# Second graph-attention layer (attention1): moving the per-head scale-and-add epilogue from VectorE to GpSimd, and redistributing the own tiles over the chunks

A Trainium2 kernel in raw Bass, reviewed for correctness before it was run.

## The reference

~~~python
import numpy as np
import jax
import jax.numpy as jnp
def _softmax(x, axis=-1):
    return jax.nn.softmax(x, axis=axis)
def _gelu(x):
    return jax.nn.gelu(x, approximate=True)
def _silu(x):
    return jax.nn.silu(x)
def _sigmoid(x):
    return jax.nn.sigmoid(x)
def _layernorm(x, axis=-1, eps=1e-5):
    m = jnp.mean(x, axis=axis, keepdims=True)
    v = jnp.var(x, axis=axis, keepdims=True)
    return (x - m) / jnp.sqrt(v + eps)
def _scatter_add(tgt, idx, src, axis=0):
    return tgt.at[idx].add(src)
def _segment_sum(src, seg, n):
    return jax.ops.segment_sum(src, seg, n)
kernel_name = 'mk_adj_preln_d4_adj_512_a4b08d'
def setup_inputs(seed: int = 0):
    np.random.seed(seed)
    _w = jnp.asarray
    def _rec_inputs():
        import jax
        import jax.numpy as jnp
        _gk = jax.random.key(seed)
        x = -0.0005207 + 1.001 * jax.random.normal(jax.random.fold_in(_gk, 1), (2708, 512), jnp.float32)
        _w = (1.0 + jnp.arange(2708, dtype=jnp.float32)) ** -0.5
        _w = _w / _w.mean()
        _pij = jnp.clip(0.0014771 * _w[:, None] * _w[None, :], 0.0, 1.0)
        _a = jax.random.uniform(jax.random.fold_in(_gk, 2), (2708, 2708)) < _pij
        _af = _a.astype(jnp.float32)
        adj = _af
        return x, adj
    x, adj = _rec_inputs()
    def _L0_gnn_setup():
        import jax, jax.numpy as jnp
        import numpy as np
        ALPHA = 0.2
        NEG_INF = -1000000000000.0
        key = jax.random.key(seed)
        k1, k2, k3, k4, k5 = jax.random.split(key, 5)
        N, F = (4096, 512)
        inp = jax.random.normal(k1, (N, F), dtype=jnp.float32)
        adj = jax.random.randint(k2, (N, N), 0, 2).astype(jnp.float32)
        W = jax.random.normal(k3, (F, F), dtype=jnp.float32) * (1.414 / np.sqrt(F))
        a = jax.random.normal(k4, (2 * F, 1), dtype=jnp.float32) * 0.05
        wtrans = jax.random.normal(k5, (2 * F, F), dtype=jnp.float32) * (1.414 / np.sqrt(1.5 * F))
        return {'inp': inp, 'adj': adj, 'W': W, 'a': a, 'wtrans': wtrans}
    _L0_gnn_all = _L0_gnn_setup()
    _L0_gnn_in = {k: v for k, v in _L0_gnn_all.items() if k in ('W', 'a', 'wtrans', )}
    del _L0_gnn_all
    def _L1_gnn_setup():
        import jax, jax.numpy as jnp
        import numpy as np
        N, IN_DIM, OUT_DIM, NHEAD = (4096, 512, 64, 8)
        LK_ALPHA = 0.2
        EPS = 1e-06
        NEG_FILL = -32768.0
        key = jax.random.key(seed)
        kx, kw, ka1, ka2, kg = jax.random.split(key, 5)
        x = jax.random.normal(kx, (N, IN_DIM), dtype=jnp.float32)
        lim_w = 1.414 * np.sqrt(6.0 / (IN_DIM + OUT_DIM * NHEAD))
        W = jax.random.uniform(kw, (IN_DIM, OUT_DIM * NHEAD), minval=-lim_w, maxval=lim_w, dtype=jnp.float32)
        lim_a = 1.414 * np.sqrt(6.0 / (OUT_DIM + NHEAD))
        a1 = jax.random.uniform(ka1, (OUT_DIM, NHEAD), minval=-lim_a, maxval=lim_a, dtype=jnp.float32)
        a2 = jax.random.uniform(ka2, (OUT_DIM, NHEAD), minval=-lim_a, maxval=lim_a, dtype=jnp.float32)
        adj = (jax.random.uniform(kg, (N, N)) < 0.05).astype(jnp.float32)
        adj = jnp.maximum(adj, jnp.eye(N, dtype=jnp.float32))
        graph = adj
        mask = adj.astype(bool)
        a_ln = jnp.ones((OUT_DIM,), dtype=jnp.float32)
        b_ln = jnp.zeros((OUT_DIM,), dtype=jnp.float32)
        return {'x': x, 'graph': graph, 'mask': mask, 'W': W, 'a1': a1, 'a2': a2, 'a_ln': a_ln, 'b_ln': b_ln}
    _L1_gnn_all = _L1_gnn_setup()
    _L1_gnn_in = {k: v for k, v in _L1_gnn_all.items() if k in ('W', 'a1', 'a2', 'a_ln', 'b_ln', )}
    del _L1_gnn_all
    def _L2_gnn_setup():
        import jax, jax.numpy as jnp
        import numpy as np
        KAPPA = -1.0
        EPS = 1e-10
        N, D_IN, D_OUT = (8192, 512, 512)
        def _artan_k(x):
            sc = np.sqrt(-KAPPA)
            return jnp.arctanh(jnp.clip(sc * x, -1.0 + 1e-07, 1.0 - 1e-07)) / sc
        def _tan_k(x):
            sc = np.sqrt(-KAPPA)
            return jnp.tanh(sc * x) / sc
        def _clamp_abs(x, eps=EPS):
            return jnp.where(x >= 0, 1.0, -1.0) * jnp.maximum(jnp.abs(x), eps)
        def _norm(x):
            return jnp.sqrt(jnp.maximum(jnp.sum(x * x, axis=-1, keepdims=True), EPS * EPS))
        def mobius_matvec(W, x):
            x_norm = _norm(x)
            mx = x @ W
            mx_norm = _norm(mx)
            res = _tan_k(mx_norm / x_norm * _artan_k(x_norm)) * (mx / mx_norm)
            return jnp.where(mx_norm <= EPS, 0.0, res)
        def mobius_scalar_mul(r, x):
            x_norm = _norm(x)
            return _tan_k(r * _artan_k(x_norm)) * (x / x_norm)
        def weighted_midpoint_lincomb(A, X):
            gamma = jnp.maximum(2.0 / (1.0 + KAPPA * jnp.sum(X * X, axis=-1, keepdims=True)), 1e-15)
            denom = _clamp_abs(A @ (gamma - 1.0))
            nom = A @ (gamma * X)
            two_mean = nom / denom
            sq = jnp.sum(two_mean * two_mean, axis=-1, keepdims=True)
            a_mean = two_mean / (1.0 + jnp.sqrt(jnp.maximum(1.0 + KAPPA * sq, EPS)))
            alpha = jnp.sum(A, axis=-1, keepdims=True)
            return mobius_scalar_mul(alpha, a_mean)
        def logmap0(x):
            xn = _norm(x)
            return _artan_k(xn) * x / xn
        def expmap0(u):
            un = _norm(u)
            return _tan_k(un) * u / un
        key = jax.random.key(seed)
        k1, k2, k3 = jax.random.split(key, 3)
        X = jax.random.normal(k1, (N, D_IN), dtype=jnp.float32) * 0.001
        A_hat = jax.random.uniform(k2, (N, N), dtype=jnp.float32) / N
        W = jax.random.normal(k3, (D_IN, D_OUT), dtype=jnp.float32) * 0.01
        return {'X': X, 'A_hat': A_hat, 'W': W}
    _L2_gnn_all = _L2_gnn_setup()
    _L2_gnn_in = {k: v for k, v in _L2_gnn_all.items() if k in ('W', )}
    del _L2_gnn_all
    def _L3_gnn_setup():
        import jax, jax.numpy as jnp
        import numpy as np
        N = 8192
        D_IN = 512
        D_OUT = 512
        NEG_BIG = -9000000000000000.0
        key = jax.random.key(seed)
        kx, ka, kw, kb, kn, ke = jax.random.split(key, 6)
        x = jax.random.normal(kx, (N, D_IN), dtype=jnp.float32)
        adj = (jax.random.uniform(ka, (N, N)) > 0.9).astype(jnp.float32)
        stdv = 1.0 / np.sqrt(D_OUT)
        weight = jax.random.uniform(kw, (D_IN, D_OUT), minval=-stdv, maxval=stdv, dtype=jnp.float32)
        bias = jax.random.uniform(kb, (D_OUT,), minval=-stdv, maxval=stdv, dtype=jnp.float32)
        node_w = jax.random.uniform(kn, (D_IN, 1), minval=-1.0, maxval=1.0, dtype=jnp.float32)
        stdv_e = 1.0 / np.sqrt(D_IN)
        edge_w = jax.random.uniform(ke, (D_IN, D_IN), minval=-stdv_e, maxval=stdv_e, dtype=jnp.float32)
        return {'x': x, 'adj': adj, 'weight': weight, 'bias': bias, 'node_w': node_w, 'edge_w': edge_w}
    _L3_gnn_all = _L3_gnn_setup()
    _L3_gnn_in = {k: v for k, v in _L3_gnn_all.items() if k in ('weight', 'bias', 'node_w', 'edge_w', )}
    del _L3_gnn_all
    return {
        "x": x,
        "adj": adj,
        "L0_gnn_W": _L0_gnn_in["W"],
        "L0_gnn_a": _L0_gnn_in["a"],
        "L0_gnn_wtrans": _L0_gnn_in["wtrans"],
        "L1_gnn_W": _L1_gnn_in["W"],
        "L1_gnn_a1": _L1_gnn_in["a1"],
        "L1_gnn_a2": _L1_gnn_in["a2"],
        "L1_gnn_a_ln": _L1_gnn_in["a_ln"],
        "L1_gnn_b_ln": _L1_gnn_in["b_ln"],
        "L2_gnn_W": _L2_gnn_in["W"],
        "L3_gnn_weight": _L3_gnn_in["weight"],
        "L3_gnn_bias": _L3_gnn_in["bias"],
        "L3_gnn_node_w": _L3_gnn_in["node_w"],
        "L3_gnn_edge_w": _L3_gnn_in["edge_w"],
    }
def reference(x, adj, L0_gnn_W, L0_gnn_a, L0_gnn_wtrans, L1_gnn_W, L1_gnn_a1, L1_gnn_a2, L1_gnn_a_ln, L1_gnn_b_ln, L2_gnn_W, L3_gnn_weight, L3_gnn_bias, L3_gnn_node_w, L3_gnn_edge_w):
    import jax
    import jax.numpy as jnp
    def _L0_gnn_ref(inp, adj, W, a, wtrans):
        import jax, jax.numpy as jnp
        import numpy as np
        ALPHA = 0.2
        NEG_INF = -1000000000000.0
        F_out = W.shape[1]
        h = inp @ W
        Wh1 = h @ a[:F_out, :]
        Wh2 = h @ a[F_out:, :]
        e = jax.nn.leaky_relu(Wh1 + Wh2.T, ALPHA)
        mask = adj > 0
        attention = jax.nn.softmax(jnp.where(mask, e, NEG_INF), axis=1)
        negative_attention = -jax.nn.softmax(jnp.where(mask, -e, NEG_INF), axis=1)
        h_prime = attention @ inp
        h_prime_negative = negative_attention @ inp
        h_prime_double = jnp.concatenate([h_prime, h_prime_negative], axis=1)
        new_h_prime = h_prime_double @ wtrans
        return jax.nn.elu(new_h_prime)
    def _L1_gnn_ref(x, graph, mask, W, a1, a2, a_ln, b_ln):
        import jax, jax.numpy as jnp
        import numpy as np
        N, IN_DIM, OUT_DIM, NHEAD = (4096, 512, 64, 8)
        LK_ALPHA = 0.2
        EPS = 1e-06
        NEG_FILL = -32768.0
        n = x.shape[0]
        nX = (x @ W).reshape(n, NHEAD, OUT_DIM).transpose(1, 0, 2)
        mean = nX.mean(-1, keepdims=True)
        std = jnp.std(nX, axis=-1, ddof=1, keepdims=True)
        nX = a_ln * (nX - mean) / (std + EPS) + b_ln
        at1 = jnp.einsum('kno,ok->kn', nX, a1)[:, :, None]
        at2 = jnp.einsum('kno,ok->kn', nX, a2)[:, :, None]
        kg = at1 + at2.transpose(0, 2, 1)
        kg = jax.nn.leaky_relu(kg, negative_slope=LK_ALPHA)
        kg = kg * graph[None, :, :]
        mg = jnp.where(mask[None, :, :], kg, NEG_FILL)
        attention = jax.nn.softmax(mg, axis=-1)
        y = attention @ nX + nX
        y = y.transpose(1, 0, 2).reshape(n, NHEAD * OUT_DIM)
        return jax.nn.elu(y)
    def _L2_gnn_ref(X, A_hat, W):
        import jax, jax.numpy as jnp
        import numpy as np
        KAPPA = -1.0
        EPS = 1e-10
        N, D_IN, D_OUT = (8192, 512, 512)
        def _artan_k(x):
            sc = np.sqrt(-KAPPA)
            return jnp.arctanh(jnp.clip(sc * x, -1.0 + 1e-07, 1.0 - 1e-07)) / sc
        def _tan_k(x):
            sc = np.sqrt(-KAPPA)
            return jnp.tanh(sc * x) / sc
        def _clamp_abs(x, eps=EPS):
            return jnp.where(x >= 0, 1.0, -1.0) * jnp.maximum(jnp.abs(x), eps)
        def _norm(x):
            return jnp.sqrt(jnp.maximum(jnp.sum(x * x, axis=-1, keepdims=True), EPS * EPS))
        def mobius_matvec(W, x):
            x_norm = _norm(x)
            mx = x @ W
            mx_norm = _norm(mx)
            res = _tan_k(mx_norm / x_norm * _artan_k(x_norm)) * (mx / mx_norm)
            return jnp.where(mx_norm <= EPS, 0.0, res)
        def mobius_scalar_mul(r, x):
            x_norm = _norm(x)
            return _tan_k(r * _artan_k(x_norm)) * (x / x_norm)
        def weighted_midpoint_lincomb(A, X):
            gamma = jnp.maximum(2.0 / (1.0 + KAPPA * jnp.sum(X * X, axis=-1, keepdims=True)), 1e-15)
            denom = _clamp_abs(A @ (gamma - 1.0))
            nom = A @ (gamma * X)
            two_mean = nom / denom
            sq = jnp.sum(two_mean * two_mean, axis=-1, keepdims=True)
            a_mean = two_mean / (1.0 + jnp.sqrt(jnp.maximum(1.0 + KAPPA * sq, EPS)))
            alpha = jnp.sum(A, axis=-1, keepdims=True)
            return mobius_scalar_mul(alpha, a_mean)
        def logmap0(x):
            xn = _norm(x)
            return _artan_k(xn) * x / xn
        def expmap0(u):
            un = _norm(u)
            return _tan_k(un) * u / un
        XW = mobius_matvec(W, X)
        AXW = weighted_midpoint_lincomb(A_hat, XW)
        return expmap0(jax.nn.relu(logmap0(AXW)))
    def _L3_gnn_ref(x, adj, weight, bias, node_w, edge_w):
        import jax, jax.numpy as jnp
        import numpy as np
        N = 8192
        D_IN = 512
        D_OUT = 512
        NEG_BIG = -9000000000000000.0
        node_att = jax.nn.softmax(x @ node_w, axis=0)
        h = x @ edge_w
        e = h @ h.T
        e = jnp.where(adj > 0, e, NEG_BIG)
        edge_att = jax.nn.softmax(e, axis=1)
        combined_att = node_att * edge_att
        support = x @ weight
        output = adj * combined_att @ support
        return output + bias
    h = jnp.maximum(_layernorm(x, axis=-1), 0.0)
    x = x + _L0_gnn_ref(h, adj, L0_gnn_W, L0_gnn_a, L0_gnn_wtrans)
    h = jnp.maximum(_layernorm(x, axis=-1), 0.0)
    x = x + _L1_gnn_ref(h, adj, adj, L1_gnn_W, L1_gnn_a1, L1_gnn_a2, L1_gnn_a_ln, L1_gnn_b_ln)
    h = jnp.maximum(_layernorm(x, axis=-1), 0.0)
    x = x + _L2_gnn_ref(h, adj, L2_gnn_W)
    h = jnp.maximum(_layernorm(x, axis=-1), 0.0)
    x = x + _L3_gnn_ref(h, adj, L3_gnn_weight, L3_gnn_bias, L3_gnn_node_w, L3_gnn_edge_w)
    return x
_drawn_inputs = setup_inputs
def setup_inputs(seed=0):
    import zlib
    import numpy as np
    out = dict(_drawn_inputs(seed))
    spreads = {'L1_gnn_a_ln': (1.0, 0.2), 'L1_gnn_b_ln': (0.0, 0.1)}
    factors = {'L2_gnn_W': 3.458,
     'L3_gnn_weight': 8.0,
     'L3_gnn_bias': 4.515,
     'L3_gnn_node_w': 8.0,
     'L3_gnn_edge_w': 8.0}
    for name, (base, spread) in spreads.items():
        noise = np.random.default_rng([zlib.crc32(name.encode()), seed]).standard_normal(out[name].shape)
        drawn = base * np.exp(spread * noise) if base else spread * noise
        out[name] = jnp.asarray(drawn.astype(out[name].dtype))
    for name, factor in factors.items():
        out[name] = (out[name] * factor).astype(out[name].dtype)
    return out
~~~

## The kernel before

This version passed the check below.

Parts that the change does not touch are left out, as marked.

~~~python
from contextlib import ExitStack
import concourse.bass as bass
from concourse import mybir
F32 = mybir.dt.float32
F16 = mybir.dt.float16
BF16 = mybir.dt.bfloat16
F8 = mybir.dt.float8e5
U32 = mybir.dt.uint32
ALU = mybir.AluOpType
ACT = mybir.ActivationFunctionType
AXX = mybir.AxisListType.X
RMAX = bass.bass_isa.ReduceOp.max
RADD = bass.bass_isa.ReduceOp.add
P = 128
N = 2708
T = -(-N // P)
NP = T * P
LAST = N - (T - 1) * P
D = 512
KC = D // P
H = 8
DH = D // H
IB = T // 2
BW = 2 * P
BIG = 1e30
CLAMP = 1e28
WS = 64.0
XMAX = 1.0 - 2.0 ** -23
ATMAX = 8.317766
CHUNKS = [(0, 2), (2, 4), (6, 6), (12, 6), (18, 4)]
def free(t):
    return t + 1
def done(t):
    return t + 3
def ds(start, size):
    return bass.ds(start, size)
def wait_count(eng, sem, count, gate):
    eng.wait_ge(sem, count)
    eng.sem_inc(gate, 1)
class Kit:
    def __init__(self, nc, stack, prefix):
        self.nc, self.stack, self.prefix, self.semaphores = nc, stack, prefix, []
    def sb(self, name, shape, dt=F32, side=None):
        return self.stack.enter_context(self.nc.sbuf_tensor(f"{self.prefix}_{name}", [P] + list(shape), dt, side=side))
    def ps(self, name, shape, dt=F32):
        return self.stack.enter_context(self.nc.psum_tensor(f"{self.prefix}_{name}", [P] + list(shape), dt))
    def sems(self, names):
        made = [self.nc.alloc_semaphore(f"{self.prefix}_{n}") for n in names.split()]
# ... lines 49 to 65 left out
def root(act, t, b, std, s):
    act.wait_ge(s["var"], t + 1)
    act.activation(std[:, b:b + 1], std[:, b:b + 1], ACT.Sqrt).then_inc(s["std"], 1)
def shift(dve, t, b, mv, std, rstd, nmr, h_ready, s, gate):
    if not isinstance(t, int) or t >= 2:
        wait_count(dve, h_ready, t - 1, gate)
# ... lines 72 to 203 left out
def prep0(nc, dram, keep):
    with ExitStack() as stack:
# ... lines 206 to 241 left out
        with nc.Block() as block:
            @block.sync
            def _(sp):
# ... lines 245 to 256 left out
                for n, name in enumerate(("a1", "a2")):
                    sp.dma_start(w[:, 0, n, :], dram[name].broadcast_to([P, D])).then_inc(a12_in, 16)
                sp.dma_start(aln, dram["aln"].broadcast_to([P, DH])).then_inc(a12_in, 16)
                sp.dma_start(bln, dram["bln"].broadcast_to([P, DH])).then_inc(a12_in, 16)
                def store_weights(k):
                    sp.wait_ge(w1_lo_made, k + 1)
# ... lines 263 to 370 left out
            def _(dve):
# ... lines 372 to 415 left out
                def dots(t, b):
                    dve.wait_ge(prod_done, done(t))
                    dve.tensor_scalar(uv[:, :, ds(t, 1)], small[:, b, 0:2].unsqueeze(2), 1 / WS, None, ALU.mult).then_inc(uv_done, 1)
                def low(t, b):
                    dve.wait_ge(z_hi_done, t + 1)
# ... lines 421 to 438 left out
def attention0(nc, dram, keep):
    with ExitStack() as stack:
        kit = Kit(nc, stack, "m0")
        HJ, UNITS, HN = T // 2, IB * T, NP // 2
        RR, RS, RE, RM, RP = 2, 3, 2, 3, 5
# ... lines 444 to 456 left out
        COPIES = (0, 32, 64)
# ... lines 458 to 474 left out
        DEN_AT, EVACUATE_AT, ISO_AT, PLUS_AT, FINISH_AT = 1, (2, 4), (15, 16), 18, 20
        O_AT, ELU_AT = (1, 3), 17
        MASK_AT, EXTREME_AT, SHIFTS_AT = (1, 3, 6, 9), (3, 5, 6, 8, 9, 10, 12, 13), 14
        x_blocks = lambda name: dram[name].rearrange("(i q p) d -> i p q d", q=2, p=P)
        js = lambda half: slice(half * HJ, (half + 1) * HJ)
        with nc.Block() as block:
            @block.sync
            def _(sp):
                def load_u(ib):
                    if ib >= 2:
                        sp.wait_ge(r_made, (ib - 1) * T)
                    src = dram["rows"][2 * ib:2 * ib + 2, :].rearrange("(o t) p -> o (t p)", o=1)
                    sp.dma_start(u_row[:, ib % 2, :], src.broadcast_to([P, BW])).then_inc(u_in[ib % 2], 16)
                def load_mask(ib, half):
                    if ib > 0:
# ... lines 490 to 500 left out
                def spread(ib):
# ... lines 502 to 506 left out
                    src = dram["part2"][ib:ib + 1, :]
                    sp.dma_start(g_row[:, ib % 2].rearrange("p s i -> p (s i)"), src.broadcast_to([P, 2 * BW])).then_inc(g_in[ib % 2], 16)
                def load_x(ib):
                    if ib > 0:
# ... lines 511 to 515 left out
                v = dram["rows"][T:2 * T, :].rearrange("(o t) p -> o (t p)", o=1)
                sp.dma_start(v_row[:], v.broadcast_to([P, NP])).then_inc(rows_in, 16)
                load_u(0)
                sp.wait_ge(rows_in, 16)
# ... lines 520 to 672 left out
            def _(dve):
# ... lines 674 to 684 left out
                def mask(m):
# ... lines 686 to 693 left out
                    dve.scalar_tensor_tensor(pm[:, m % RM], e[:, m % RE], 1.0,
                                             at32[:, half, part, :].unsqueeze(1).broadcast_to([P, 2, BW]), ALU.min, ALU.mult).then_inc(pm_made, 1)
                def low(m):
                    dve.wait_ge(hi_made, m + 1)
# ... lines 698 to 704 left out
                def denominator(ib):
                    dve.wait_ge(acc_made, 2 * ib + 1)
                    if ib > 0:
                        dve.wait_ge(o_made, 2 * ib)
                        dve.wait_ge(y_made, 2 * ib)
                    dve.scalar_tensor_tensor(den[:], iso[:, 2 * ib:2 * ib + 2].unsqueeze(2).broadcast_to([P, 2, 2]), float(N),
                                             rowsum[:, ib % 2, 0:4].rearrange("p (q s) -> p q s", s=2), ALU.mult, ALU.add).then_inc(den_made, 1)
                    dve.wait_ge(den_made, ib + 1)
                    dve.reciprocal(den[:], den[:]).then_inc(rden_made, 1)
                def evacuate(ib, q):
# ... lines 715 to 718 left out
                    if ib > 0:
                        dve.wait_ge(x_made, ib)
                    dve.scalar_tensor_tensor(y[:, q], acc[:, n % 3, 0], den[:, q, 0:1], o[:, q], ALU.mult, ALU.subtract).then_inc(y_made, 1)
                def isolated(ib, q):
                    dve.wait_ge(y_made, 2 * ib + q + 1)
                    dve.scalar_tensor_tensor(y[:, q], cd[:], iso[:, 2 * ib + q:2 * ib + q + 1], y[:, q], ALU.mult, ALU.add).then_inc(iso_made, 1)
                def plus(ib):
# ... lines 726 to 794 left out
                def spread_first():
                    wide = o[:, 0, :].rearrange("p (s q c) -> p s q c", s=2, q=2)
                    dve.wait_ge(ext_link, 6)
                    dve.tensor_copy(wide, g[:].unsqueeze(3).broadcast_to([P, 2, 2, P])).then_inc(wide_made, 1)
                    dve.wait_ge(turned, 1)
                    dve.tensor_copy(g_row[:, 0].rearrange("p s i -> p (s i)"), acc[:, 2, 0]).then_inc(g_first, 1)
# ... lines 801 to 843 left out
            def _(pe):
# ... lines 845 to 848 left out
                def products(ib, j, q):
                    m, n = ib * T + j, 2 * ib + q
                    if j == 0:
                        if n >= 3:
                            pe.wait_ge(y_made, n - 2)
                        if n == 2:
                            pe.wait_ge(g_first, 1)
# ... lines 856 to 893 left out
def prep1(nc, dram, keep):
    with ExitStack() as stack:
# ... lines 896 to 898 left out
        NX = D + 2 * H
# ... lines 900 to 902 left out
        CH = [(2, 2), (4, 2), (6, 6), (12, 6), (18, 4)]
# ... lines 904 to 927 left out
        with nc.Block() as block:
            @block.sync
            def _(sp):
# ... lines 931 to 940 left out
                sp.dma_start(valid[:], dram["valid"]).then_inc(v_in, 16)
                sp.dma_start(keep["aln"][:], dram["aln"].broadcast_to([P, DH])).then_inc(ln_in, 16)
                sp.dma_start(keep["bln"][:], dram["bln"].broadcast_to([P, DH])).then_inc(ln_in, 16)
                sp.dma_start(w2[:], dram["w2"].rearrange("(k p) n -> p k n", p=P)).then_inc(w2_in, 16)
                sp.wait_ge(iso_copied, 1)
                sp.dma_start(dram["isos"], isoT[0:T, :].bitcast(F16)).then_inc(iso_out, 16)
                def store(t, b):
                    sp.wait_ge(c_made, done(t))
                    sp.dma_start(dram["c1"].rearrange("(t p) d -> t p d", p=P)[ds(t, 1)].rearrange("o p d -> p (o d)"),
                                 c_out[:, b, :]).then_inc(c_stored[b], 16)
# ... lines 951 to 966 left out
            def _(act):
# ... lines 968 to 978 left out
                def finish(t, b):
                    act.wait_ge(prod_done, done(t))
                    act.wait_ge(c_stored[b], 8 * (t - b) + 16)
                    act.activation(c_out[:, b, :], main[:, b, :], ACT.Copy, scale=1 / WS).then_inc(c_made, 1)
                    act.activation(c[:, 0, ds(t, 1), 0:DH].rearrange("p o d -> p (o d)"), main[:, b, 0:DH], ACT.Copy, scale=1 / WS).then_inc(c_copied, 1)
                    act.wait_ge(ss_done, free(t))
# ... lines 985 to 1032 left out
            def _(dve):
# ... lines 1034 to 1074 left out
                for n in range(2):
                    then(dve.tensor_tensor(at[:, n * H:(n + 1) * H, :], at[:, n * H:(n + 1) * H, :], r[:], ALU.mult))
                then(dve.tensor_tensor(at[:], at[:], ab[:].unsqueeze(2).broadcast_to([P, 2 * H, T]), ALU.add))
                then(dve.tensor_tensor(r[:], r[:], valid[:].unsqueeze(1).broadcast_to([P, H, T]), ALU.mult))
                dve.tensor_reduce(gm[:], at[:, H:2 * H, :], AXX, ALU.max).then_inc(g_made, 1)
                dve.wait_ge(g_all, 1)
                g = gall[:].unsqueeze(2).broadcast_to([P, H, T])
                then(dve.tensor_tensor(nv[:], g, at[:, H:2 * H, :], ALU.subtract))
                then(dve.tensor_tensor(t1[:], at[:, 0:H, :], g, ALU.add))
# ... lines 1084 to 1090 left out
                dve.wait_ge(e_made, 3)
                here_too = valid[:].unsqueeze(1).broadcast_to([P, H, T])
                then(dve.scalar_tensor_tensor(d1[:], d1[:], YS * LS, here_too, ALU.mult, ALU.mult))
                then(dve.scalar_tensor_tensor(d2[:], d2[:], YS * LS, here_too, ALU.mult, ALU.mult))
                then(dve.memset(d2[ISO:ISO + 1, :, T - 1], YS * LS))
                then(dve.memset(nv[ISO:ISO + 1, :, T - 1], NEVER))
                dve.wait_ge(ln_in, 32)
                then(dve.tensor_scalar(keep["bln"][:], keep["bln"][:], 2.0, 1.0, ALU.mult, ALU.add))
                then(dve.tensor_tensor(keep["bln"][:], keep["bln"][:], keep["aln"][:], ALU.subtract))
        kit.close()
YS = 4096.0
STEEP = 2.0 ** 80
LS = 2048.0
ISO, NEVER = 96, 1e9
BLOCKS = [(0, 4), (4, 4), (8, 3)]
def first_h(x_all, t):
    return x_all[:, 4 + t, :]
def first_h(x_all, t):
    return x_all[:, 4 + t, :]
def attention1(nc, dram, keep):
    with ExitStack() as stack:
        kit = Kit(nc, stack, "m1")
        NB, CJ = len(BLOCKS), 4
        CH = [(j0, min(CJ, T - j0)) for j0 in range(0, T, CJ)]
        NC, ALL = len(CH), H * len(BLOCKS)
        RA, RB, RU, RC = 3, 3, 3, 3
        WIDE, HT, NT = 4 * BW, T // 2, 8
        OWN = {0: (3,), 2: (11,), 4: (19,)}
        own = lambda ch: OWN.get(ch, ())
        at8 = keep["at8"][:].bitcast(U32)
        above, b01, c01 = (kit.sb(n, [ring, CJ, WIDE], F8) for n, ring in (("above", RA), ("b01", RB), ("c01", RB)))
        above_w, b01_w, c01_w = (ring[:].bitcast(U32) for ring in (above, b01, c01))
        u = kit.sb("u", [RU, WIDE])
        c = keep["c"]
        x_all = keep["x_all"]
        room = x_all[:].rearrange("p t d -> p (t d)")
        FIRST, G7 = 4, ALL - NB
        Y, Y_AT = T * P, (0, 2 * FIRST * D)
        y = [room[:, at:at + Y].bitcast(F16).rearrange("p (t n c) -> p t n c", n=2, c=2 * DH) for at in Y_AT]
        halves = lambda of: of.rearrange("p t (l e) -> p t l e", l=2)
        tree = room[:, Y:Y + HT * DH].rearrange("p (t e) -> p t e", e=DH)
        at = Y_AT[1] + Y
        yf = room[:, at:at + T * DH].rearrange("p (t e) -> p t e", e=DH)
        at += T * DH
        lowp, both = (room[:, at + i * 2 * NT * DH:at + (i + 1) * 2 * NT * DH].rearrange("p (t n e) -> p t n e", n=2, e=DH) for i in range(2))
        at += 4 * NT * DH
        rmv = room[:, at:at + 2 * FIRST].rearrange("p (t n) -> p t n", n=2)
        rstd, rrstd, rnmr = (room[:, at + i * FIRST:at + (i + 1) * FIRST] for i in (2, 3, 4))
        first_y = x_all[:, FIRST:2 * FIRST, :]
        rstats = kit.sb("rstats", [FIRST, 6])
        nvs, cs, minus = kit.sb("nvs", [H, T]), kit.sb("cs", [DH]), kit.sb("minus", [1])
        aln, bln, iso = keep["aln"], keep["bln"], keep["iso"]
        num, ex, yo, den = kit.sb("num", [NT, DH]), kit.sb("ex", [NT, DH]), kit.sb("yo", [2, NT, DH]), kit.sb("den", [NT])
        acc = kit.ps("acc", [2, 4, 512])
        r, f2, d1, d2, nv = (keep[n] for n in ("r1", "f2", "d1", "d2", "nv"))
        u_in, c_in, y_out = (kit.sems(n) for n in ("u_in0 u_in1 u_in2", "c_in0 c_in1 c_in2", "y_out0 y_out1"))
        (set_up, scaled, tree_made, cs_made, mean_made, yf_made, yhi_made, ylo_made, above_made, own_made, b_ready, c_ready, b_used, c_used,
         low_made, both_made, part_made, num_made, den_made, rden_made, yo_made, aln_made, y_made, e_made, eone_made, stretched, c_made, minus_made) = kit.sems(
            "set_up scaled tree_made cs_made mean_made yf_made yhi_made ylo_made above_made own_made b_ready c_ready b_used c_used "
            "low_made both_made part_made num_made den_made rden_made yo_made aln_made y_made e_made eone_made stretched c_made minus_made")
        (first_in, rx_made, rstats_made, rmv_made, rvar_made, rstd_made, rrstd_made, rnmr_made, rh_made) = kit.sems(
            "first_in rx_made rstats_made rmv_made rvar_made rstd_made rrstd_made rnmr_made rh_made")
        def acc_view(g, nt):
            return acc[:, g % 2].rearrange("p b c -> p (b c)")[:, 0:nt * 4 * DH].rearrange("p (t n l e) -> p t n l e", n=2, l=2, e=DH)
        def size(n):
            i0, nb = BLOCKS[n]
            return 2 * nb, 2 * i0
        def over_tiles(ap):
            return ap.unsqueeze(2).broadcast_to([P, ap.shape[1], DH])
        def part(k, hf):
            return slice(hf * HT, (hf + 1) * HT) if k == 0 else slice(0, T)
# ... lines 1162 to 1170 left out
        with nc.Block() as block:
            @block.sync
            def _(sp):
                def load_c(k):
                    src = dram["c1"].rearrange("(t p) (k e) -> k p t e", p=P, e=DH)[k]
                    sp.dma_start(c[:, k % RC], src).then_inc(c_in[k % RC], 16)
                def load_u(g):
                    k, n = divmod(g, NB)
                    i0, nb = BLOCKS[n]
                    src = dram["rows1"].rearrange("(k t) p -> k (t p)", k=H)[k:k + 1, i0 * BW:(i0 + nb) * BW]
                    sp.dma_start(u[:, g % RU, 0:nb * BW], src.broadcast_to([P, nb * BW])).then_inc(u_in[g % RU], 16)
                def store_y(g):
                    k, n = divmod(g, NB)
                    nt, t0 = size(n)
                    sp.wait_ge(eone_made, g + 1)
                    sp.dma_start(dram["y1"].rearrange("(t p) (k e) -> k p t e", p=P, e=DH)[k, :, t0:t0 + nt, :],
                                 yo[:, g % 2, 0:nt, :]).then_inc(y_out[g % 2], 16)
                sp.sem_inc(c_in[0], 16)
                for g in range(RU):
# ... lines 1190 to 1192 left out
                for g in range(ALL):
# ... lines 1194 to 1196 left out
                    if n == 1 and k > 0 and k + 2 < H:
                        sp.wait_ge(y_made, k * NB)
                        load_c(k + 2)
                    if g == G7 + 1:
# ... lines 1201 to 1205 left out
                        sp.dma_start(first_y[:, :, 0:D - DH], tiles(dram["y1"])[:, 0:FIRST, 0:D - DH]).then_inc(first_in, 16)
                    if g + RU < ALL:
                        sp.wait_ge(b_ready, (g + 1) * NC)
                        load_u(g + RU)
                store_y(ALL - 2)
                store_y(ALL - 1)
                for out in y_out:
                    sp.wait_ge(out, 16 * (ALL // 2))
            @block.gpsimd
            def _(pool):
                steps = [0]
                def then(ins):
                    steps[0] += 1
                    ins.then_inc(tree_made, 1)
                    pool.wait_ge(tree_made, steps[0])
                def mean(k):
                    of = c[:, k % RC]
                    pool.wait_ge(scaled, once(k))
                    then(pool.tensor_tensor(tree[:, 0:HT], of[:, 0:HT], of[:, HT:T], ALU.add))
                    then(pool.tensor_tensor(tree[:, 0:5], tree[:, 0:5], tree[:, 5:10], ALU.add))
                    then(pool.tensor_tensor(tree[:, 0:2], tree[:, 0:2], tree[:, 2:4], ALU.add))
                    then(pool.tensor_tensor(tree[:, 0], tree[:, 0], tree[:, 1], ALU.add))
                    then(pool.tensor_tensor(tree[:, 4], tree[:, 4], tree[:, 10], ALU.add))
                    then(pool.tensor_tensor(tree[:, 0], tree[:, 0], tree[:, 4], ALU.add))
                    pool.partition_all_reduce(cs[:], tree[:, 0], P, RADD).then_inc(cs_made, 1)
                    pool.wait_ge(cs_made, k + 1)
                    pool.tensor_scalar(of[ISO:ISO + 1, T - 1, :], cs[ISO:ISO + 1, :], 1.0 / N, None, ALU.mult).then_inc(mean_made, 1)
                def shift(k):
                    of = c[:, k % RC]
                    pool.wait_ge(yf_made, turn(k, 1))
                    pool.tensor_tensor(of, of, aln[:].unsqueeze(1).broadcast_to([P, T, DH]), ALU.mult).then_inc(stretched, 1)
                    pool.wait_ge(stretched, k + 1)
                    pool.tensor_tensor(of, of, bln[:].unsqueeze(1).broadcast_to([P, T, DH]), ALU.add).then_inc(c_made, 1)
                pool.memset(minus[:], -1.0).then_inc(minus_made, 1)
                for k in range(H):
                    mean(k)
                    shift(k)
            @block.scalar
            def _(act):
                def exp(g):
                    nt, t0 = size(g % NB)
                    act.wait_ge(y_made, g + 1)
                    act.wait_ge(minus_made, 1)
                    if g > 0:
                        act.wait_ge(eone_made, g)
                    act.activation(ex[:, 0:nt], yo[:, g % 2, 0:nt], ACT.Exp, bias=minus[:, 0:1]).then_inc(e_made, 1)
                def split(k, n, hf=1):
                    of = part(k, hf)
                    act.wait_ge(yf_made, turn(k, n, hf))
                    if k >= 2:
                        act.wait_ge(c_used, (k - 1) * NB * NC)
                    act.activation(halves(y[k % 2][:, of, n])[:, :, 0], yf[:, of, :], ACT.Copy, scale=1 / LS).then_inc(yhi_made, 1)
                def low(g):
                    nt, t0 = size(g % NB)
                    act.wait_ge(c_used, (g + 1) * NC)
                    if g > 0:
                        act.wait_ge(both_made, g)
                    act.activation(lowp[:, 0:nt], acc_view(g, nt)[:, :, :, 1], ACT.Copy, scale=1 / LS).then_inc(low_made, 1)
                def compare(g, ch):
                    k, n = divmod(g, NB)
                    j0, nj = CH[ch]
                    q, w = g * NC + ch, BLOCKS[n][1] * BW
# ... lines 1268 to 1283 left out
                act.wait_ge(set_up, 1)
                for g in range(ALL):
                    k, n = divmod(g, NB)
                    act.wait_ge(u_in[g % RU], 16 * (g // RU + 1))
# ... lines 1288 to 1308 left out
            def _(dve):
# ... lines 1310 to 1340 left out
                def join(g):
                    nt, t0 = size(g % NB)
                    dve.wait_ge(low_made, g + 1)
                    dve.tensor_tensor(both[:, 0:nt], acc_view(g, nt)[:, :, :, 0], lowp[:, 0:nt], ALU.add).then_inc(both_made, 1)
                def shrink(g):
                    k, n = divmod(g, NB)
                    nt, t0 = size(n)
                    dve.wait_ge(both_made, g + 1)
                    dve.tensor_tensor(both[:, 0:nt, 1], both[:, 0:nt, 1], over_tiles(f2[:, k, t0:t0 + nt]), ALU.mult).then_inc(part_made, 1)
                def total(g):
                    nt, t0 = size(g % NB)
                    dve.wait_ge(part_made, g + 1)
                    dve.tensor_tensor(num[:, 0:nt], both[:, 0:nt, 0], both[:, 0:nt, 1], ALU.add).then_inc(num_made, 1)
                def weights(g):
                    nt, t0 = size(g % NB)
                    dve.wait_ge(num_made, g + 1)
                    dve.tensor_reduce(den[:, 0:nt], num[:, 0:nt], AXX, ALU.add).then_inc(den_made, 1)
                def bound(g):
                    nt, t0 = size(g % NB)
                    dve.wait_ge(den_made, 2 * g + 1)
                    dve.tensor_scalar(den[:, 0:nt], den[:, 0:nt], 1.0 / DH, 1e-30, ALU.mult, ALU.max).then_inc(den_made, 1)
                def invert(g):
                    nt, t0 = size(g % NB)
                    dve.wait_ge(den_made, 2 * g + 2)
                    dve.reciprocal(den[:, 0:nt], den[:, 0:nt]).then_inc(rden_made, 1)
                def divide(g):
                    nt, t0 = size(g % NB)
                    dve.wait_ge(rden_made, g + 1)
                    if g >= 2:
                        dve.wait_ge(y_out[g % 2], 16 * (g // 2))
                    dve.tensor_tensor(yo[:, g % 2, 0:nt], num[:, 0:nt], over_tiles(den[:, 0:nt]), ALU.mult).then_inc(yo_made, 1)
                def stretch(g):
                    nt, t0 = size(g % NB)
                    dve.wait_ge(yo_made, g + 1)
                    dve.tensor_tensor(yo[:, g % 2, 0:nt], yo[:, g % 2, 0:nt], aln[:].unsqueeze(1).broadcast_to([P, nt, DH]), ALU.mult).then_inc(aln_made, 1)
                def add_own(g):
                    k, n = divmod(g, NB)
                    nt, t0 = size(n)
                    dve.wait_ge(aln_made, g + 1)
                    dve.wait_ge(c_made, k + 1)
                    dve.tensor_tensor(yo[:, g % 2, 0:nt], yo[:, g % 2, 0:nt], c[:, k % RC, t0:t0 + nt, :], ALU.add).then_inc(y_made, 1)
                def elu(g):
                    nt, t0 = size(g % NB)
                    dve.wait_ge(e_made, g + 1)
                    dve.scalar_tensor_tensor(yo[:, g % 2, 0:nt], ex[:, 0:nt], 1.0, yo[:, g % 2, 0:nt], ALU.min, ALU.max).then_inc(eone_made, 1)
                def normalise(k, hf=1):
                    dve.wait_ge(c_in[k % RC], 16 * (k // RC + 1))
                    of = c[:, k % RC, part(k, hf), :]
                    dve.tensor_tensor(of, of, over_tiles(r[:, k, part(k, hf)]), ALU.mult).then_inc(scaled, 1)
                def weigh(k, n, hf=1):
                    of = part(k, hf)
                    dve.wait_ge(scaled, once(k, hf))
                    if hf == 1:
                        dve.wait_ge(mean_made, k + 1)
                    if turn(k, n, hf) > 1:
                        dve.wait_ge(ylo_made, turn(k, n, hf) - 1)
                    dve.scalar_tensor_tensor(yf[:, of, :], c[:, k % RC, of, :], 1.0, over_tiles((d1, d2)[n][:, k, of]), ALU.add, ALU.mult).then_inc(yf_made, 1)
                def rest(k, n, hf=1):
                    of = part(k, hf)
                    hi, lo = (halves(y[k % 2][:, of, n])[:, :, l] for l in range(2))
                    dve.wait_ge(yhi_made, turn(k, n, hf))
                    dve.scalar_tensor_tensor(lo, hi, -LS, yf[:, of, :], ALU.mult, ALU.add).then_inc(ylo_made, 1)
# ... lines 1403 to 1406 left out
                def row_sums_of_last_head():
                    dve.wait_ge(eone_made, G7 + 1)
                    dve.wait_ge(first_in, 32)
                    of = slice(D - DH, D)
                    dve.scalar_tensor_tensor(x_all[:, 0:FIRST, of], yo[:, G7 % 2, 0:FIRST], -1.0, x_all[:, 0:FIRST, of], ALU.add, ALU.add).then_inc(rx_made, 1)
                def row_stats():
                    dve.wait_ge(rx_made, 2)
# ... lines 1414 to 1418 left out
                    for t in range(FIRST):
                        last = dve.bn_aggr(rmv[:, t, :], rstats[:, t, :])
                    last.then_inc(rmv_made, 1)
                def row_variance():
                    dve.wait_ge(rmv_made, 1)
                    dve.tensor_scalar(rstd[:], rmv[:, :, 1], 1e-5, None, ALU.add).then_inc(rvar_made, 1)
                def row_invert():
                    dve.wait_ge(rstd_made, 1)
                    dve.reciprocal(rrstd[:], rstd[:]).then_inc(rrstd_made, 1)
                def row_shift():
                    dve.wait_ge(rrstd_made, 1)
                    dve.scalar_tensor_tensor(rnmr[:], rmv[:, :, 0], -1.0, rrstd[:], ALU.mult, ALU.mult).then_inc(rnmr_made, 1)
                def between(g, ch):
                    k, n = divmod(g, NB)
                    if g > 0:
                        if ch == 2:
                            shrink(g - 1)
                        if ch == 3:
                            weights(g - 1)
                        if ch == 4:
                            invert(g - 1)
                        if ch == 5:
                            stretch(g - 1)
                    if k + 1 < H:
                        if (n, ch) == (0, 4):
                            normalise(k + 1)
                        if (n, ch) == (1, 0):
                            weigh(k + 1, 0)
                        if (n, ch) == (2, 1):
                            rest(k + 1, 1)
                    if g == 0 and ch == 1:
                        weigh(0, 0, 1)
                    if g == 0 and ch == 2:
                        rest(0, 0, 1)
                    if g == 0 and ch == 3:
                        rest(0, 1, 1)
                    if g == ALL - 1 and ch == 0:
                        row_sums()
                def after(g, ch):
                    k, n = divmod(g, NB)
                    if g > 0:
                        if ch == 1:
                            join(g - 1)
                        if ch == 2:
                            total(g - 1)
                        if ch == 3:
                            bound(g - 1)
                        if ch == 4:
                            divide(g - 1)
                        if ch == 5:
                            add_own(g - 1)
                    if g > 1 and ch == 2:
                        elu(g - 2)
                    if k + 1 < H:
                        if (n, ch) == (1, 3):
                            rest(k + 1, 0)
                        if (n, ch) == (1, 4):
                            weigh(k + 1, 1)
                    if g == 0 and ch == 2:
                        weigh(0, 1, 1)
                    if g == ALL - 1:
                        if ch == 2:
                            row_sums_of_last_head()
                        if ch == 3:
                            row_stats()
                        if ch == 4:
                            row_moments()
                        if ch == 5:
                            row_variance()
                dve.tensor_scalar(nvs[:], nv[:], -STEEP, None, ALU.mult).then_inc(set_up, 1)
                normalise(0, 0)
                weigh(0, 0, 0)
                dve.tensor_tensor(f2[:], f2[:], iso[:].unsqueeze(1).broadcast_to([P, H, T]), ALU.max)
                normalise(0, 1)
                rest(0, 0, 0)
                weigh(0, 1, 0)
                compare(0)
                rest(0, 1, 0)
                for g in range(ALL):
                    for ch in range(NC):
                        make(g, ch)
                        between(g, ch)
                        rest_of(g, ch)
                        after(g, ch)
                        if g * NC + ch + 1 < ALL * NC:
                            compare(g * NC + ch + 1)
                elu(ALL - 2)
                row_invert()
                join(ALL - 1)
                row_shift()
                shrink(ALL - 1)
                total(ALL - 1)
                weights(ALL - 1)
                bound(ALL - 1)
                invert(ALL - 1)
                divide(ALL - 1)
                stretch(ALL - 1)
                add_own(ALL - 1)
                elu(ALL - 1)
            @block.tensor
            def _(pe):
                def products(g, ch, n, ring):
                    k = g // NB
                    i0, nb = BLOCKS[g % NB]
                    j0, nj = CH[ch]
                    q = g * NC + ch
                    for t in range(2 * nb):
                        to = acc[:, g % 2, t // 2, (t % 2) * 256 + n * P:(t % 2) * 256 + (n + 1) * P]
                        for j in range(nj):
                            last = pe.matmul(to, ring[:, q % RB, j, t * P:(t + 1) * P], y[k % 2][:, j0 + j, n],
                                             start=(n == 0 and ch == 0 and j == 0 and t % 2 == 0), stop=(ch == NC - 1 and j == nj - 1),
                                             skip_group_check=True)
                    return last
                for g in range(ALL):
                    k = g // NB
                    if g >= 2:
                        pe.wait_ge(both_made, g - 1)
                    for ch in range(NC):
                        q, hf = g * NC + ch, (sum(CH[ch]) - 1) // HT
# ... lines 1538 to 1546 left out
XS = 2.0 ** -10
EMIN = 2.0 ** -25
# ... lines 1549 to 1612 left out
def midpoint2(nc, dram, keep):
    with ExitStack() as stack:
        kit = Kit(nc, stack, "m2")
        HJ, EA = T // 2, 12
        FIRST, FD = 4, 2
        GROUPS = [(4, 2), (6, 2), (8, 6), (14, 8)]
# ... lines 1619 to 1628 left out
        NX = 2 * D + 1
# ... lines 1630 to 1639 left out
        DUOS = T // 2
# ... lines 1641 to 1658 left out
        X_AT = range(EA + 5, T)
        SETTLE_AT = (0, 1, 2, 3, 4, 6, 7, 8, 9)
# ... lines 1661 to 1670 left out
        with nc.Block() as block:
# ... lines 1672 to 1850 left out
            def _(dve):
# ... lines 1852 to 1898 left out
                def tile(ib, q):
                    t = 2 * ib + q
                    dve.wait_ge(prod_done, t + 1)
                    dve.tensor_copy(sm[:, :, ds(t, 1)], small[:, q, 0:3].unsqueeze(2)).then_inc(sm_made, 1)
                    dve.wait_ge(low_made, t + 1)
                    dve.wait_ge(rsq_made, free(t))
# ... lines 1905 to 1969 left out
def prep3(nc, dram, keep):
    with ExitStack() as stack:
# ... lines 1972 to 1974 left out
        NX = 2 * D + 1
# ... lines 1976 to 2081 left out
def attention3(nc, dram, keep):
    with ExitStack() as stack:
        kit = Kit(nc, stack, "m3")
        CW, SB, RL, RX = 512, 3, 3, 3
        low = nc.dram_tensor("low3", (T, P, (T - 1) * P), F32).ap()
        rows = lambda t: LAST if t == T - 1 else P
        first = lambda t: t * P
        EC = [[(n0, min(CW, N - n0)) for n0 in range(first(t), N, CW)] for t in range(T)]
        BASE = [sum(len(EC[i]) for i in range(t)) for t in range(T + 1)]
        GROUPS = [[(g, min(8, T - g)) for g in range(t, T, 8)] for t in range(T)]
        GBASE = [sum(len(GROUPS[i]) for i in range(t)) for t in range(T + 1)]
# ... lines 2093 to 2120 left out
        CUT = (T - 1) * P
# ... lines 2122 to 2133 left out
        STORED = [(t, c) for t in range(T) for c in range(len(EC[t])) if pieces(t, c)]
        SLOT = {tc: i % RL for i, tc in enumerate(STORED)}
# ... lines 2136 to 2167 left out
        TREE = [0, 1]
        for t in range(2, T):
            TREE.append(TREE[-1] + len(tree_steps(t)))
        with nc.Block() as block:
            @block.sync
            def _(sp):
# ... lines 2174 to 2207 left out
                sp.dma_start(valid[:], dram["valid"]).then_inc(v_in, 16)
                sp.dma_start(bias[:], dram["bias3"].broadcast_to([P, D])).then_inc(bias_in, 16)
                load_x(0)
                for r0, part in ((32, s_lo), (64, s_hi)):
# ... lines 2212 to 2237 left out
            def _(pe):
# ... lines 2239 to 2300 left out
                SPREAD_AT = 4
# ... lines 2302 to 2319 left out
            def _(dve):
# ... lines 2321 to 2376 left out
                def row_copies(t):
                    r, b = rows(t), t % 2
                    dve.wait_ge(nm_made, t + 1)
                    if t >= 2:
                        dve.wait_ge(mb_made, t - 1)
                    dve.tensor_copy(nmb[0:r, :], nm[0:r, b, :].broadcast_to([r, P])).then_inc(nmb_made, 1)
                def weight(t):
                    r, b = rows(t), t % 2
# ... lines 2385 to 2393 left out
                def subtract(t):
                    r = rows(t)
                    dve.wait_ge(mb_made, t)
                    dve.wait_ge(tree, TREE[t])
                    dve.tensor_tensor(lower(t), lower(t), maxB[:, 0:r].unsqueeze(1).broadcast_to([P, t, r]), ALU.add).then_inc(sub_made, 1)
                def low_upper(t):
                    r, b, n0 = rows(t), t % 2, first(t)
# ... lines 2401 to 2552 left out
def build(nc, dram):
    dram = dram | {"w1s": nc.dram_tensor("w1s", (2, P, KC * (D + 2 * H)), F16).ap(),
                   "w2s": nc.dram_tensor("w2s", (2, P, KC, D), F16).ap(),
                   "at8": nc.dram_tensor("at8", (IB, P, T, P), F16).ap(), "isos": nc.dram_tensor("isos", (T, P // 2), F16).ap()}
    with ExitStack() as stack:
# ... lines 2558 to 2566 left out
        keep["w1_in"], keep["x1_out"] = (nc.alloc_semaphore(n) for n in ("w1_in", "x1_out"))
# ... lines 2568 to 2627 left out
SCRATCH = {"rows": (2 * T, P), "rows1": (H * T, P), "at16": (IB, P, T, BW), "x1": (NP, D), "x2": (NP, D), "x3": (NP, D),
           "c1": (NP, D), "y1": (NP, D), "part2": (NP, D)}
def kernel(**inputs):
# ... lines 2631 to 2634 left out
    dram = {name: nc.dram_tensor(name, a.shape, F32, kind="ExternalInput").ap() for name, a in arrays.items()}
    for name, shape in SCRATCH.items():
        dram[name] = nc.dram_tensor(name, shape, F16 if name == "at16" else F32).ap()
    dram["out"] = nc.dram_tensor("out", (N, D), F32, kind="ExternalOutput").ap()
# ... lines 2639 to 2642 left out
~~~

## The change

The change takes two elementwise steps of the output epilogue, `stretch` (multiply by `aln`) and `add_own` (add the node's own normalised row), off the busy VectorE queue and gives them to GpSimd. GpSimd now walks the 24 (head, block) groups and places the next head's column mean and shift around the middle block of each head. With VectorE lighter, the `OWN` table is spread over four chunks instead of three to rebalance the comparison work.

~~~diff
--- before.py
+++ after.py
@@ -1114,9 +1114,9 @@
         CH = [(j0, min(CJ, T - j0)) for j0 in range(0, T, CJ)]
         NC, ALL = len(CH), H * len(BLOCKS)
         RA, RB, RU, RC = 3, 3, 3, 3
         WIDE, HT, NT = 4 * BW, T // 2, 8
-        OWN = {0: (3,), 2: (11,), 4: (19,)}
+        OWN = {0: (3,), 1: (7,), 3: (15,), 4: (19,)}
         own = lambda ch: OWN.get(ch, ())
         at8 = keep["at8"][:].bitcast(U32)
         above, b01, c01 = (kit.sb(n, [ring, CJ, WIDE], F8) for n, ring in (("above", RA), ("b01", RB), ("c01", RB)))
         above_w, b01_w, c01_w = (ring[:].bitcast(U32) for ring in (above, b01, c01))
@@ -1235,12 +1235,29 @@
                     pool.wait_ge(yf_made, turn(k, 1))
                     pool.tensor_tensor(of, of, aln[:].unsqueeze(1).broadcast_to([P, T, DH]), ALU.mult).then_inc(stretched, 1)
                     pool.wait_ge(stretched, k + 1)
                     pool.tensor_tensor(of, of, bln[:].unsqueeze(1).broadcast_to([P, T, DH]), ALU.add).then_inc(c_made, 1)
+                def stretch(g):
+                    nt, t0 = size(g % NB)
+                    pool.wait_ge(yo_made, g + 1)
+                    pool.tensor_tensor(yo[:, g % 2, 0:nt], yo[:, g % 2, 0:nt], aln[:].unsqueeze(1).broadcast_to([P, nt, DH]), ALU.mult).then_inc(aln_made, 1)
+                def add_own(g):
+                    k, n = divmod(g, NB)
+                    nt, t0 = size(n)
+                    pool.wait_ge(aln_made, g + 1)
+                    pool.wait_ge(c_made, k + 1)
+                    pool.tensor_tensor(yo[:, g % 2, 0:nt], yo[:, g % 2, 0:nt], c[:, k % RC, t0:t0 + nt, :], ALU.add).then_inc(y_made, 1)
                 pool.memset(minus[:], -1.0).then_inc(minus_made, 1)
-                for k in range(H):
-                    mean(k)
-                    shift(k)
+                mean(0)
+                shift(0)
+                for g in range(ALL):
+                    k, n = divmod(g, NB)
+                    if n == 1 and k + 1 < H:
+                        mean(k + 1)
+                    stretch(g)
+                    add_own(g)
+                    if n == 1 and k + 1 < H:
+                        shift(k + 1)
             @block.scalar
             def _(act):
                 def exp(g):
                     nt, t0 = size(g % NB)
@@ -1368,18 +1385,8 @@
                     dve.wait_ge(rden_made, g + 1)
                     if g >= 2:
                         dve.wait_ge(y_out[g % 2], 16 * (g // 2))
                     dve.tensor_tensor(yo[:, g % 2, 0:nt], num[:, 0:nt], over_tiles(den[:, 0:nt]), ALU.mult).then_inc(yo_made, 1)
-                def stretch(g):
-                    nt, t0 = size(g % NB)
-                    dve.wait_ge(yo_made, g + 1)
-                    dve.tensor_tensor(yo[:, g % 2, 0:nt], yo[:, g % 2, 0:nt], aln[:].unsqueeze(1).broadcast_to([P, nt, DH]), ALU.mult).then_inc(aln_made, 1)
-                def add_own(g):
-                    k, n = divmod(g, NB)
-                    nt, t0 = size(n)
-                    dve.wait_ge(aln_made, g + 1)
-                    dve.wait_ge(c_made, k + 1)
-                    dve.tensor_tensor(yo[:, g % 2, 0:nt], yo[:, g % 2, 0:nt], c[:, k % RC, t0:t0 + nt, :], ALU.add).then_inc(y_made, 1)
                 def elu(g):
                     nt, t0 = size(g % NB)
                     dve.wait_ge(e_made, g + 1)
                     dve.scalar_tensor_tensor(yo[:, g % 2, 0:nt], ex[:, 0:nt], 1.0, yo[:, g % 2, 0:nt], ALU.min, ALU.max).then_inc(eone_made, 1)
@@ -1436,10 +1443,8 @@
                         if ch == 3:
                             weights(g - 1)
                         if ch == 4:
                             invert(g - 1)
-                        if ch == 5:
-                            stretch(g - 1)
                     if k + 1 < H:
                         if (n, ch) == (0, 4):
                             normalise(k + 1)
                         if (n, ch) == (1, 0):
@@ -1464,10 +1469,8 @@
                         if ch == 3:
                             bound(g - 1)
                         if ch == 4:
                             divide(g - 1)
-                        if ch == 5:
-                            add_own(g - 1)
                     if g > 1 and ch == 2:
                         elu(g - 2)
                     if k + 1 < H:
                         if (n, ch) == (1, 3):
@@ -1511,10 +1514,8 @@
                 weights(ALL - 1)
                 bound(ALL - 1)
                 invert(ALL - 1)
                 divide(ALL - 1)
-                stretch(ALL - 1)
-                add_own(ALL - 1)
                 elu(ALL - 1)
             @block.tensor
             def _(pe):
                 def products(g, ch, n, ring):
~~~

## The check

The check is the build for the chip, then a run in the instruction-level simulator with its race detector on. The run must end, and the outputs must be finite and agree with the reference within bounds. The ways it can end:

A. it passes
B. a data race: two accesses to the same memory (SBUF, PSUM or DRAM) that nothing orders, a PSUM bank conflict among them
C. a semaphore race: a wait that different increments can meet, or an increment or clear that is not ordered with a wait and can change what the wait sees
D. deadlock or hang: instructions wait on each other for ever, whether the build finds the cycle, the simulator stops, or the run times out
E. NaN or inf turns up in an output or on the way
F. wrong values: finite, but they differ from the reference by more than the check allows
G. a read of memory that was never written or still holds another tile's data, or an access out of bounds
H. the build refuses the kernel: no space, an operand or instruction that the hardware rules do not allow, or a check of the builder such as low-precision accumulation
I. the chip stops the program with an error

## The review, before the run

**Least trusted place: the new GpSimd order against the waits in VectorE's loop.** `NB` = 3, `H` = 8, `ALL` = 24, `NC` = 6. GpSimd used to run only `mean(k)` and `shift(k)`, so it could run ahead of the epilogue. Its program now reads: `mean(0)`, `shift(0)`, `stretch(0)`, `add_own(0)`, then at g = 1 `mean(1)`, `stretch(1)`, `add_own(1)`, `shift(1)`, and so on.

What `stretch(0)` needs:
- It executes `pool.wait_ge(yo_made, g + 1)`, that is `yo_made` ≥ 1.
- Only `divide(0)` supplies that increment.
- VectorE calls `divide(g - 1)` in `after(g, 4)`, so `divide(0)` runs at g = 1, ch = 4. The epilogue lags its group by one.

What VectorE needs before it gets there:
- At g = 1, ch = 0, `between` has (n, ch) == (1, 0) and calls `weigh(1, 0)`.
- `hf` defaults to 1, so it executes `dve.wait_ge(mean_made, k + 1)` with k = 1, that is `mean_made` ≥ 2.
- In the code shown, only the last instruction of `mean` increments `mean_made`. The second increment is therefore `mean(1)`.
- On GpSimd, `mean(1)` stands after `stretch(0)` and `add_own(0)` in the same in-order queue.

The cycle is closed. VectorE at (1, 0) waits for `mean(1)`. GpSimd is at `stretch(0)` waiting for `divide(0)`. `divide(0)` lies four chunks further on in VectorE's queue. The values stand at `mean_made` = 1 and `yo_made` = 0.

No other call of `divide(0)` exists; the tail calls only `divide(ALL - 1)`. In the old order `mean(1)` followed `shift(0)`, which needs only the `weigh(0, ...)` calls made before the loop and in g = 0, so the wait was met. Testing `n == 0` for `mean(k + 1)` would put it ahead of `stretch(3k)` and break the cycle. This matches the first cause of a hang in the Trainium skill's "Debugging Trainium Hangs": an unsatisfiable set of semaphore waits.

**Group 0 reaches that point.** `mean(0)` needs the two `normalise(0, ...)` calls, which precede the loop. `shift(0)` needs `weigh(0, 1, 1)`, issued in `after(0, 2)`. Neither needs the epilogue.

**`yo` ownership, if it ran.** `divide` (VectorE), `stretch` and `add_own` (GpSimd), `exp` (ScalarE) and `elu` (VectorE) are chained by `yo_made`, `aln_made`, `y_made` and `e_made`. Reuse of a slot waits on `y_out[g % 2]`. This is ordered.

**GpSimd after GpSimd.** `add_own` waits for `aln_made` ≥ g + 1 before it reads what `stretch` wrote. The skill's "GPSIMD Engine Reference" says consecutive Pool instructions are no barrier between cores; the wait covers this.

**`c` ring.** `load_c(k + 2)` still waits for `y_made` ≥ 3k. The counts are unchanged, with one increment per group, now all from GpSimd. `add_own` still waits for `c_made` ≥ k + 1.

**Counts.** `aln_made` and `y_made` get 24 increments each, and the removed VectorE calls leave no second producer. The tail `elu(23)` waits on `e_made`, which follows `y_made`.

**Legality.** The moved operands `yo`, `aln` and `c` are all in SBUF, so GpSimd may touch them. Shapes and dtypes are the same, and no buffer was added.

**`OWN`.** Tile 7 lies in chunk 1 (4–7), tile 15 in chunk 3 (12–15), tile 3 in chunk 0 and tile 19 in chunk 4. The code consuming `own(ch)` is not shown. A hard-coded count of three there would be a second fault, but the shown accessor is generic.

**Numerics.** The same multiply and add run on another engine, so no meaningful drift is expected.

Chances: A 2%, B 1%, C 1%, D 93%, E 0.5%, F 1%, G 0.5%, H 1%, I 0%.

Forecast: D

## The result

The version deadlocked.

~~~text
DeadlockException: Deadlock detected!
simulate(): machine quiescent with 50 timeline(s) still parked — deadlock:
  core 0 I-14154: parked on SemWait { wait: SyncWait { sync_type: semaphore, id: 118, ant_name: Some("m1_b_ready"), wait_mode: sem_ge_imm, wait_value: Some(12), wait_reg: None }, receive_overhead_ns: 0 }
  core 0 I-14282: parked on SemWait { wait: SyncWait { sync_type: semaphore, id: 128, ant_name: Some("m1_yo_made"), wait_mode: sem_ge_imm, wait_value: Some(1), wait_reg: None }, receive_overhead_ns: 35 }
  core 0 I-14284: parked on DeviceAcquire { device: Engine { engine: Pool, component: WAIT_STAGE }, role: OTHER, parts: DeviceParts { mask: 65535, mode: 0 } }
  core 0 I-14591: parked on SemWait { wait: SyncWait { sync_type: semaphore, id: 113, ant_name: Some("m1_yf_made"), wait_mode: sem_ge_imm, wait_value: Some(5), wait_reg: None }, receive_overhead_ns: 8 }
  core 0 I-14593: parked on DeviceAcquire { device: Engine { engine: Activation, component: WAIT_STAGE }, role: OTHER, parts: DeviceParts { mask: 65535, mode: 0 } }
  core 0 I-14594: parked on DeviceAcquire { device: Engine { engine: Activation, component: WAIT_STAGE }, role: OTHER, parts: DeviceParts { mask: 65535, mode: 0 } }
  core 0 I-14595: parked on DeviceAcquire { device: Engine { engine: Activation, component: WAIT_STAGE }, role: OTHER, parts: DeviceParts { mask: 65535, mode: 0 } }
  core 0 I-14597: parked on DeviceAcquire { device: Engine { engine: Activation, component: WAIT_STAGE }, role: OTHER, parts: DeviceParts { mask: 65535, mode: 0 } }
  core 0 I-14598: parked on DeviceAcquire { device: Engine { engine: Activation, component: WAIT_STAGE }, role: OTHER, parts: DeviceParts { mask: 65535, mode: 0 } }
  core 0 I-14599: parked on DeviceAcquire { device: Engine { engine: Activation, component: WAIT_STAGE }, role: OTHER, parts: DeviceParts { mask: 65535, mode: 0 } }
  core 0 I-14601: parked on DeviceAcquire { device: Engine { engine: Activation, component: WAIT_STAGE }, role: OTHER, parts: DeviceParts { mask: 65535, mode: 0 } }
  core 0 I-14602: parked on DeviceAcquire { device: Engine { engine: Activation, component: WAIT_STAGE }, role: OTHER, parts: DeviceParts { mask: 65535, mode: 0 } }
  core 0 I-15453: parked on SemWait { wait: SyncWait { sync_type: semaphore, id: 112, ant_name: Some("m1_mean_made"), wait_mode: sem_ge_imm, wait_value: Some(2), wait_reg: None }, receive_overhead_ns: 11 }
  core 0 I-17712: parked on DeviceAcquire { device: Engine { engine: PE, component: WAIT_STAGE }, role: OTHER, parts: DeviceParts { mask: 65535, mode: 0 } }
[cut]
~~~

## The repair

A later version passed the same check. Against the failing version:

~~~diff
--- before.py
+++ after.py
@@ -1245,19 +1245,19 @@
                     nt, t0 = size(n)
                     pool.wait_ge(aln_made, g + 1)
                     pool.wait_ge(c_made, k + 1)
                     pool.tensor_tensor(yo[:, g % 2, 0:nt], yo[:, g % 2, 0:nt], c[:, k % RC, t0:t0 + nt, :], ALU.add).then_inc(y_made, 1)
                 pool.memset(minus[:], -1.0).then_inc(minus_made, 1)
                 mean(0)
                 shift(0)
                 for g in range(ALL):
                     k, n = divmod(g, NB)
-                    if n == 1 and k + 1 < H:
+                    if n == 0 and k + 1 < H:
                         mean(k + 1)
                     stretch(g)
                     add_own(g)
                     if n == 1 and k + 1 < H:
                         shift(k + 1)
             @block.scalar
             def _(act):
                 def exp(g):
                     nt, t0 = size(g % NB)
~~~

## Why

The fault is the place of `mean(k + 1)` in the new GpSimd loop, together with the steps that now stand in front of it. The guard `if n == 1 and k + 1 < H:` puts `mean(1)` into trip g = 1. By then trip g = 0 has already issued `stretch(0)` and `add_own(0)`.

The two programs in code order:

- GpSimd: `mean(0)`, `shift(0)`, then in trip 0 `stretch(0)` and `add_own(0)`, then in trip 1 `mean(1)`.
- VectorE: all of g = 0. Then at g = 1, ch = 0, `between` calls `weigh(k + 1, 0)` with k = 0, that is `weigh(1, 0)`. At g = 1, ch = 4, `after` calls `divide(g - 1)`, that is `divide(0)`.

With `hf` at its default of 1, `weigh(1, 0)` executes `dve.wait_ge(mean_made, k + 1)` with k = 1, so it waits for `mean_made` ≥ 2. The second increment comes from the last instruction of `mean(1)`. On GpSimd that instruction lies behind `stretch(0)`, which executes `pool.wait_ge(yo_made, g + 1)` with g = 0. The first `yo_made` increment comes from `divide(0)`, which on VectorE lies four chunks behind `weigh(1, 0)`. Each queue holds, further down, the increment that the other waits for at its head.

The tool shows both halves: a wait on `m1_mean_made` for 2 and a wait on `m1_yo_made` for 1. That GpSimd had reached the second wait shows that `mean(0)` and `shift(0)` were not the obstacle.

Other waits follow from the cycle:

- `m1_yf_made` for 5: head 0 makes four `weigh` calls, (0, 0, 0), (0, 1, 0), (0, 0, 1) and (0, 1, 1). The fifth increment would come from `weigh(1, 0)`, the blocked step.
- `m1_b_ready` for 12: the sync engine's `sp.wait_ge(b_ready, (g + 1) * NC)` with g = 1 and `NC` = 6, the end of group 1. The step that raises `b_ready` is among the lines left out.
- The `DeviceAcquire` lines on Pool, Activation and PE are instructions waiting for their engine's wait stage. Those on Pool and Activation are in keeping with the semaphore waits already found there.

The repair changes one line, `if n == 0 and k + 1 < H:`. Now `mean(1)` stands in trip 0 before `stretch(0)`. It waits on `scaled`, which `normalise(1)` raises at g = 0, ch = 4, ahead of `weigh(1, 0)`.

For a later head, `mean(k + 1)` comes after `add_own(3k - 1)`. That needs `divide(3k - 1)`, issued at g = 3k, ch = 4, still before `weigh(k + 1, 0)` at g = 3k + 1, ch = 0. The order holds for every head. This is a cure: no wait was weakened or dropped, and the later version passed the same check.

`shift(k + 1)` can stay at `n == 1`. It needs `weigh(k + 1, 1)` from ch = 4 of that group, and in the code shown its result is first needed by `add_own(3k + 3)`.

The `OWN` table has no part in the fault, and the repair leaves it as it was. Deleting `stretch` and `add_own` from VectorE is not wrong in itself. Moving them into an in-order queue in front of `mean(1)` is what closed the loop.

The evidence does not settle which wait holds the PE, because its `SemWait` line is not among those printed and the list is cut. The failing run never got past group 1, so it says nothing about later groups. The pass of the later version covers them only for the repaired order.

## On a chip

Yes. The code's waits form a cycle between two in-order queues, so on a chip the run would hang until the execution timeout; the Trainium skill's "Debugging Trainium Hangs" names an unsatisfiable set of semaphore waits as a cause of a kernel hang. No chip run is shown.

## The review in hindsight

The review forecast D, and the run showed the cycle it described. The deciding step was to write both queues in order and notice that the epilogue lags its group by one: "so `divide(0)` runs at g = 1, ch = 4". Set against `weigh(1, 0)` at ch = 0 of the same group, that puts the wait ahead of the release.

Its stated values, `mean_made` = 1 and `yo_made` = 0, fit the tool's waits for 2 and 1. It also named the edit that the later version made, testing `n == 0`, and rightly found no fault in the counts, the `yo` chain or, as far as the code shown went, `OWN`.

It gave no check of that edit for later heads, nor of `shift` staying at `n == 1`. Both come out safe when traced, so the forecast lost nothing by it.

## What to carry to other kernels

When work moves to another engine's in-order queue, everything behind it in that queue inherits its waits. List what the new neighbours release, and check that no one needs it before the moved step's own input is made. Software-pipelined code needs real trip numbers here: a step called with `g - 1` late in a group can be released later than a step of the next head called early in that group. Counts that balance over the whole run, as they did here, do not show that the order is possible.
